# A change to a kernel

A Trainium2 kernel in raw Bass. Each change is traced through the code before it is run; then its result is given, and at the end why.

## The inputs

From the reference program:

~~~python
kernel_name = 'mk_adaln_ffn_d1_seqx_r4_4c2e21'
~~~

The reference program's inputs, by name, type and shape:

~~~text
x: float32 [8, 512, 256]
itok_B_0_6: int32 [8]
L0_cond_down_w: float32 [8, 256, 128]
L0_cond_down_b: float32 [8, 128]
L0_cond_up_w: float32 [8, 128, 256]
L0_cond_up_b: float32 [8, 256]
L0_cond_ln_g: float32 [8, 256]
L0_cond_ln_b: float32 [8, 256]
L0_ffn_w_gate: float32 [768, 256]
L0_ffn_w_up: float32 [768, 256]
L0_ffn_w_down: float32 [256, 768]
~~~

## The kernel

This version passes the check below. Lines that stand in the diff are not repeated here, as marked.

~~~python
from contextlib import ExitStack
import concourse.bass as bass
from concourse import mybir
P = 128
F32 = mybir.dt.float32
I16 = mybir.dt.int16
I32 = mybir.dt.int32
ALU = mybir.AluOpType
ACT = mybir.ActivationFunctionType
AX = mybir.AxisListType
BLOCK = 32
W_QMAX = 7.0
A_QMAX = 32767.0
TINY = 1e-12
LN_EPS = 1e-5
SIG_STEPS = 65536.0
INT_ROUND = 1.5 * 2.0 ** 23
def adaln_ffn_kernel(nc, x, profile, down_w, down_b, up_w, up_b, ln_g, ln_b, w_gate, w_up, w_down, out):
    T, S, H = x.shape
    NPROF, _, K = down_w.shape
    I = w_gate.shape[0]
    Q = S // P
    HC, IC = H // P, I // P
    NPAIR = IC // 2
    TE = HC * S
    TI = IC * S
# ... lines 27 to 32 stand in the diff
    spill = nc.dram_tensor("up_spill", [KEEP, P, TI], F32, kind="Internal").ap()
    with ExitStack() as ctx:
        def sb(name, shape, dt=F32):
# ... lines 36 to 46 stand in the diff
        NPC = 1 + 2 * HC
        pcols = sb("pcols", [P, NPC, T])
        ids = sb("ids", [NPROF, T], I32)
        hot = sb("hot", [NPROF, T])
        prof_i = sb("prof_i", [NPROF, 1], I32)
        prof = sb("prof", [NPROF, 1])
        sc = sb("sc", [P, 32])
        mx = sb("mx", [P, 3 * T])
        mx2 = sb("mx2", [P, 2 * T])
        pm = sb("pm", [P, 2])
        row = sb("row", [1, 2])
# ... lines 58 to 71 stand in the diff
        xs = [cut(gbuf, TE) for _ in range(T)]
        wd = [cut(gbuf, HC * K) for _ in range(T)]
        wu = [cut(gbuf, H) for _ in range(T)]
        bu = [cut(gbuf, H) for _ in range(T)]
        xT = [cut(gbuf, TE) for _ in range(2)]
        xb = [cut(gbuf, TE) for _ in range(2)]
        ys = [cut(gbuf, TE) for _ in range(2)]
        yn = [cut(gbuf, TE) for _ in range(2)]
        zT = [cut(gbuf, S) for _ in range(2)]
        prows = cut(gbuf, K + 2 * H)[0:NPROF, :]
# ... lines 82 to 88 stand in the diff
        at[0] = CQ
# ... lines 90 to 102 stand in the diff
        wnat_in = [sem(f"wnat_in{m}") for m in range(3)]
        const_ok, hot_ok = sem("const_ok"), sem("hot_ok")
        pcol_ps, pcol_sb = sem("pcol_ps"), sem("pcol_sb")
        xT_ps, xT_sb, z_ps, z_sb, y_ps, y_sb = (sem(n) for n in ("xT_ps", "xT_sb", "z_ps", "z_sb", "y_ps", "y_sb"))
        xb_ok, stat_ok, mv_ok, var_ok, rstd_ok, yn_ok = (sem(n) for n in ("xb_ok", "stat_ok", "mv_ok", "var_ok", "rstd_ok", "yn_ok"))
        c_ps, c_sb, cmax_ok = sem("c_ps"), sem("c_sb"), sem("cmax_ok")
        wamax_ok, wscale_ok, wint_ok, wdeq_ok, wT_ps, wT_sb = (
            sem(n) for n in ("wamax_ok", "wscale_ok", "wint_ok", "wdeq_ok", "wT_ps", "wT_sb"))
        max_ok, maxT_ps, max_row, max_bc = (sem(n) for n in ("max_ok", "maxT_ps", "max_row", "max_bc"))
        calc = sem("calc")
        cround, cq_ok = sem("cround"), sem("cq_ok")
# ... lines 114 to 124 stand in the diff
        turns = [[(1, wuT, 0, 8, 6)], [(1, wuT, 8, 12, 6), (2, wdT, 0, 4, 7)], [(2, wdT, 4, 12, 6)]]
        NTURN = len(turns)
        assert IC * HC == 12
        S_C, INV_C, S_G, K_G, S_U, K_U, S_H, K_H, S_HU, S_O, K_O, S_GS, TMP = range(13)
        def col(k):
            return sc[:, k:k + 1]
        ctx.enter_context(nc.allow_non_contiguous_dma(reason="rows of biases"))
        block = ctx.enter_context(nc.Block())
        @block.sync
        def _(sp):
            sp.dma_start(ids[:, :], profile.rearrange("(a t) -> a t", a=1).to_broadcast([NPROF, T])).then_inc(ids_in, 16)
            sp.dma_start(xs[0], x_t[0]).then_inc(x_in[0], 16)
            sp.dma_start(prows[:, 0:K], down_b).then_inc(prow_in, 16)
            sp.dma_start(prows[:, K:K + H], ln_g).then_inc(prow_in, 16)
            sp.dma_start(prows[:, K + H:K + 2 * H], ln_b).then_inc(prow_in, 16)
            sp.wait_ge(ids_in, 16)
            for t in range(T):
                r = sp.value_load(ids[0:1, t:t + 1], min_val=0, max_val=NPROF - 1)
                sp.dma_start(wd[t].rearrange("p (c k) -> p c k", c=HC),
                             down_w[bass.ds(r, 1), :, :].rearrange("a (c p) k -> p (a c) k", p=P)).then_inc(w_in[t], 16)
                sp.dma_start(wu[t], up_w[bass.ds(r, 1), :, :].rearrange("a k h -> k (a h)")).then_inc(w_in[t], 16)
# ... lines 146 to 152 stand in the diff
            for n in range(KEEP):
                sp.wait_ge(pair_sb, 3 + NPAIR * (T + 1 + n))
# ... lines 155 to 173 stand in the diff
                sp.wait_ge(o_sb, T - 2 + s + 1)
                sp.dma_start(out_t[T - 2 + s], ot[s]).then_inc(stored[s], 16)
            for s in range(2):
                sp.wait_ge(stored[s], 16 * (T // 2))
        @block.gpsimd
        def _(pool):
            pool.memset(ident[:, :], 0.0).then_inc(const_ok, 1)
            pool.wait_ge(const_ok, 1)
            pool.affine_select(out=ident[:, :], in_=ident[:, :], compare_op=ALU.not_equal, fill=1.0, base=0,
                               pattern=[[-1, P]], channel_multiplier=1).then_inc(const_ok, 1)
            pool.memset(ones[:, :], 1.0).then_inc(const_ok, 1)
            pool.memset(half_neg[:, :], -0.5).then_inc(const_ok, 1)
            pool.iota(prof_i[:, :], pattern=[[0, 1]], base=0, channel_multiplier=1).then_inc(const_ok, 1)
            def add_bias(t):
                pool.wait_ge(x_in[t], 16)
                pool.wait_ge(w_in[t], 48)
                if t >= 2:
                    pool.wait_ge(y_sb, t - 1)
                pool.tensor_tensor(xb[t % 2].rearrange("p (q h) -> p q h", q=Q),
                                   xs[t].rearrange("p (q h) -> p q h", q=Q),
                                   bu[t].rearrange("p (a h) -> p a h", a=1).to_broadcast([P, Q, H]),
                                   ALU.add).then_inc(xb_ok, 1)
            def quantise_weight(m):
                pool.wait_ge(wscale_ok, m + 1)
# ... lines 198 to 208 stand in the diff
            for t in range(T):
                pool.wait_ge(var_ok, t + 1)
# ... lines 211 to 230 stand in the diff
                act.wait_ge(xT_ps, t + 1)
                if t >= 2:
                    act.wait_ge(z_ps, t - 1)
                act.activation(xT[t % 2], ps[:, 0:HC, :], ACT.Copy).then_inc(xT_sb, 1)
            def relu_z(t):
                act.wait_ge(z_ps, t + 1)
                if t >= 2:
                    act.wait_ge(y_ps, t - 1)
                act.activation(zT[t % 2], ps[:, 2, :], ACT.Relu, bias=pcols[:, 0, t:t + 1]).then_inc(z_sb, 1)
            def scale_c(t):
                act.wait_ge(c_ps, t + 1)
                for c in range(HC):
                    act.activation(ubuf[:, TE * t + S * c:TE * t + S * (c + 1)], ps[:, 5 + c, :], ACT.Identity,
                                   scale=pcols[:, 1 + c, t:t + 1], bias=pcols[:, 1 + HC + c, t:t + 1]).then_inc(c_sb, 1)
            copy_xT(0)
            act.wait_ge(pcol_ps, 1)
            act.activation(pcols[:, :, :], ps[:, 7, 0:NPC * T].rearrange("p (n t) -> p n t", t=T), ACT.Copy).then_inc(pcol_sb, 1)
            act.wait_ge(pcol_sb, 1)
            for t in range(T):
                if t + 1 < T:
                    copy_xT(t + 1)
                relu_z(t)
                if t >= 2:
                    scale_c(t - 2)
            for t in range(T - 2, T):
                scale_c(t)
            def copy_weights(r):
                act.wait_ge(wT_ps, r + 2)
                for _, wT, lo, hi, bank in turns[r]:
                    banks = (hi - lo) // 4
                    act.activation(wT[:, P * lo:P * hi], ps[:, bank:bank + banks, :].rearrange("p b n -> p (b n)"),
                                   ACT.Copy).then_inc(wT_sb, 1)
            def copy_gate(t):
# ... lines 264 to 270 stand in the diff
                act.activation(wgT[:, 4 * P * b:4 * P * (b + 1)], ps[:, b, :], ACT.Copy).then_inc(pair_sb, 1)
            with act.Fori(0, T - NTURN) as t:
                copy_gate(t)
            for r in range(NTURN):
# ... lines 275 to 310 stand in the diff
            with act.Fori(1, T // 2) as k:
                for s in range(2):
                    act.wait_ge(o_ps, 2 * k + s - 1)
                    widen(k, s)
        @block.vector
        def _(dve):
            count = [0]
            def small(ins):
                count[0] += 1
                ins.then_inc(calc, 1)
                dve.wait_ge(calc, count[0])
            def reduce_abs(o, i):
                return dve.tensor_reduce(o, i, AX.X, ALU.max, apply_absolute_value=True)
            rounds = [0]
            def global_max(sources):
                rounds[0] += 1
                for k, s in enumerate(sources):
                    small(dve.reduce_max(pm[:, k:k + 1], s, AX.X))
                dve.sem_inc(max_ok, 1)
                dve.wait_ge(maxT_ps, rounds[0])
                n = len(sources)
                dve.tensor_reduce(row[:, 0:n], ps[0:1, 7, 0:n * P].rearrange("a (n p) -> a n p", p=P), AX.X,
# ... lines 333 to 338 stand in the diff
            dve.tensor_scalar(hot[:, :], ids[:, :], prof[:, 0:1], None, ALU.is_equal).then_inc(hot_ok, 1)
            def weight_scales(m):
                dve.wait_ge(wnat_in[m], 16)
                reduce_abs(wscale[:, m, 1, :], wnat[m].rearrange("p (n b) -> p n b", b=BLOCK)).then_inc(wamax_ok, 1)
# ... lines 343 to 355 stand in the diff
                dve.wait_ge(y_sb, t + 1)
                for q in range(Q):
                    dve.bn_stats(stats[:, s, q, :], ys[s][:, H * q:H * (q + 1)]).then_inc(stat_ok, 1)
                for q in range(Q):
                    dve.wait_ge(stat_ok, Q * t + q + 1)
                    ins = dve.bn_aggr(mv[:, s, q, :], stats[:, s, q, :])
                ins.then_inc(mv_ok, 1)
                dve.wait_ge(mv_ok, t + 1)
                dve.tensor_scalar(rstd[:, s, :], mv[:, s, :, 1], LN_EPS, None, ALU.add).then_inc(var_ok, 1)
                if t >= 2:
                    take_cmax(t - 2)
                dve.wait_ge(rstd_ok, t + 1)
                if t >= 2:
                    dve.wait_ge(c_ps, t - 1)
                for q in range(Q):
                    ins = dve.tensor_scalar(yn[s][:, H * q:H * (q + 1)], ys[s][:, H * q:H * (q + 1)],
                                            mv[:, s, q, 0:1], rstd[:, s, q:q + 1], ALU.subtract, ALU.mult)
                ins.then_inc(yn_ok, 1)
            for t in range(T - 2, T):
                take_cmax(t)
            dve.wait_ge(cmax_ok, T)
            cmax, = global_max([mx[:, 0:T]])
            small(dve.tensor_scalar(col(S_C), cmax, 1.0 / A_QMAX, TINY, ALU.mult, ALU.max))
            small(dve.reciprocal(col(INV_C), col(S_C)))
            with dve.Fori(0, T) as t:
                ct = ubuf[:, bass.ds(TE * t, TE)]
                dve.tensor_scalar(ct, ct, col(INV_C), INT_ROUND, ALU.mult, ALU.add).then_inc(cround, 1)
                dve.wait_ge(cround, t + 1)
                dve.tensor_scalar(ct, ct, INT_ROUND, None, ALU.subtract).then_inc(cq_ok, 1)
            for m in (1, 2):
                weight_scales(m)
            with dve.Fori(0, T) as t:
# ... lines 388 to 446 stand in the diff
                dve.wait_ge(xr_in[s], 16 * k + 16)
                if wait_stored:
# ... lines 449 to 454 stand in the diff
                dve.wait_ge(oq32_ok, 2 * s + 2)
                round_product(2 + s, s)
                add_residual(0, s, wait_stored=False)
            with dve.Fori(1, T // 2 - 1) as k:
                for s in range(2):
                    dve.wait_ge(oq32_ok, 4 * k + 2 * s + 2)
                    round_product(2 * k + 2 + s, s)
                    add_residual(k, s)
            for s in range(2):
                add_residual(T // 2 - 1, s)
        @block.tensor
        def _(pe):
            pe.wait_ge(const_ok, 5)
            def transpose_x(t):
                pe.wait_ge(x_in[t], 16)
                if t >= 1:
                    pe.wait_ge(xT_sb, t)
                for c in range(HC):
                    for q in range(Q):
                        ins = pe.transpose(ps[:, c, P * q:P * (q + 1)], xs[t][:, H * q + P * c:H * q + P * (c + 1)], ident[:, :])
                ins.then_inc(xT_ps, 1)
            def project_down(t):
                pe.wait_ge(w_in[t], 48)
                pe.wait_ge(xT_sb, t + 1)
                if t >= 1:
                    pe.wait_ge(z_sb, t)
                for c in range(HC):
                    ins = pe.matmul(ps[:, 2, :], wd[t][:, K * c:K * (c + 1)], xT[t % 2][:, S * c:S * (c + 1)],
                                    start=c == 0, stop=c == HC - 1)
                ins.then_inc(z_ps, 1)
            def project_up(t):
                pe.wait_ge(z_sb, t + 1)
                if t >= 1:
                    pe.wait_ge(y_sb, t)
                for q in range(Q):
                    ins = pe.matmul(ps[:, 3 + q // 2, H * (q % 2):H * (q % 2 + 1)], zT[t % 2][:, P * q:P * (q + 1)],
                                    wu[t], start=True, stop=True)
                ins.then_inc(y_ps, 1)
            def transpose_y(t):
                pe.wait_ge(yn_ok, t + 1)
                if t >= 1:
                    pe.wait_ge(c_sb, HC * t)
                for c in range(HC):
                    for q in range(Q):
                        ins = pe.transpose(ps[:, 5 + c, P * q:P * (q + 1)], yn[t % 2][:, H * q + P * c:H * q + P * (c + 1)], ident[:, :])
                ins.then_inc(c_ps, 1)
            transpose_x(0)
            pe.wait_ge(prow_in, 48)
            pe.wait_ge(hot_ok, 1)
            for n in range(NPC):
                ins = pe.matmul(ps[:, 7, T * n:T * (n + 1)], prows[:, P * n:P * (n + 1)], hot[:, :], start=True, stop=True)
            ins.then_inc(pcol_ps, 1)
            for t in range(T):
                if t + 1 < T:
                    transpose_x(t + 1)
                project_down(t)
                project_up(t)
                if t >= 2:
                    transpose_y(t - 2)
            for t in range(T - 2, T):
                transpose_y(t)
            def turn_weight(m, lo, hi, bank):
                pe.wait_ge(wdeq_ok, m + 1)
                for n in range(lo, hi):
                    if m < 2:
                        c, j = n // IC, n % IC
                        src = wdeq[m][:, H * j + P * c:H * j + P * (c + 1)]
                    else:
                        j, c = n // HC, n % HC
                        src = wdeq[m][:, I * c + P * j:I * c + P * (j + 1)]
                    ins = pe.transpose(ps[:, bank + (n - lo) // 4, P * ((n - lo) % 4):P * ((n - lo) % 4 + 1)], src, ident[:, :])
                return ins
            turn_weight(0, 0, IC * HC, 0).then_inc(wT_ps, 1)
            rounds = [0]
            def spread_max(n):
                rounds[0] += 1
                pe.wait_ge(max_ok, rounds[0])
                for k in range(n):
                    ins = pe.transpose(ps[0:1, 7, P * k:P * (k + 1)], pm[:, k:k + 1], ident[:, :])
                ins.then_inc(maxT_ps, 1)
                pe.wait_ge(max_row, rounds[0])
                pe.matmul(ps[:, 7, 256:256 + n], ones[:, :], row[:, 0:n], start=True, stop=True).then_inc(max_bc, 1)
            spread_max(1)
            pe.wait_ge(pair_sb, 3)
            def project(wT, position, counted, pairs=range(NPAIR)):
                for q in pairs:
                    pe.wait_ge(pair_sb, NPAIR * counted + q + 1)
                    for j in (2 * q, 2 * q + 1):
                        for c in range(HC):
                            ins = pe.matmul(ps[:, j, :], wT[:, I * c + P * j:I * c + P * (j + 1)],
                                            ubuf[:, bass.ds(TE * position + S * c, S)], start=c == 0, stop=c == HC - 1)
                    ins.then_inc(pair_ps, 1)
            with pe.Fori(0, T - NTURN) as t:
                pe.wait_ge(cq_ok, t + 1)
                project(wgT, t, t)
            copied = 0
            for r in range(NTURN):
                if r:
                    pe.wait_ge(wT_sb, copied)
                for m, _, lo, hi, bank in turns[r]:
                    ins = turn_weight(m, lo, hi, bank)
                    copied += 1
                ins.then_inc(wT_ps, 1)
                pe.wait_ge(cq_ok, T - NTURN + r + 1)
                project(wgT, T - NTURN + r, T - NTURN + r)
            pe.wait_ge(wT_sb, copied)
            project(wuT, KEEP, T, range(1))
            spread_max(1)
# ... lines 563 to 571 stand in the diff
                for q in range(Q):
                    for j in range(IC):
                        ins = pe.matmul(ps[:, 2 * s + q // 2, H * (q % 2):H * (q % 2 + 1)],
                                        oq32[s][:, S * j + P * q:S * j + P * (q + 1)],
                                        wdT[:, H * j:H * (j + 1)], start=j == 0, stop=j == IC - 1)
                ins.then_inc(o_ps, 1)
            pe.wait_ge(pair_sb, 3 + 2 * T * NPAIR)
            for s in range(2):
                project_out(0, s)
            with pe.Fori(1, T // 2) as k:
                for s in range(2):
                    pe.wait_ge(o_sb, 2 * k + s - 1)
                    project_out(k, s)
_INS = ["x", "itok_B_0_6", "L0_cond_down_w", "L0_cond_down_b", "L0_cond_up_w", "L0_cond_up_b", "L0_cond_ln_g",
        "L0_cond_ln_b", "L0_ffn_w_gate", "L0_ffn_w_up", "L0_ffn_w_down"]
def kernel(**inputs):
    import numpy as np
    import concourse.bacc as bacc
    from concourse import mybir as mb
    from concourse.bass_utils import run_bass_kernel_spmd
    nc = bacc.Bacc("TRN2", target_bir_lowering=False, num_devices=1)
    arrays, args = {}, []
    for name in _INS:
        a = np.ascontiguousarray(inputs[name])
        arrays[f"in_{name}"] = a
        args.append(nc.dram_tensor(f"in_{name}", a.shape, mb.dt.from_np(a.dtype), kind="ExternalInput").ap())
    shape = inputs["x"].shape
    args.append(nc.dram_tensor("out_0", shape, mb.dt.float32, kind="ExternalOutput").ap())
    adaln_ffn_kernel(nc, *args)
    r = run_bass_kernel_spmd(nc, [arrays], core_ids=[0])
    return r.results[0]["out_0"]
~~~

## The check

Each version is built for the chip and then run in the instruction-level simulator with its race detector on. The run must end, and the outputs must be finite and agree with the reference within bounds. A version can fail by a data race, a semaphore race, a deadlock, NaN or inf, wrong values, a read of memory that it has not written, or a refusal by the build. The simulator fills memory that was never written with NaN and refuses most reads of bytes that still belong to an earlier tile.

## Change 1, to the kernel above

~~~diff
--- before.py
+++ after.py
@@ -27,6 +27,7 @@
     HALF = TI // 2
     WN = HC * I
     KEEP = T // 2
+    UPS_BESIDE_GATE, HABS_BESIDE_UP = 19, 4
     assert S == 512 and K == P and IC % 2 == 0 and T % 4 == 0 and Q % 2 == 0
     x_t = x.rearrange("t (p q) h -> t p (q h)", q=Q)
     out_t = out.rearrange("t (p q) h -> t p (q h)", q=Q)
@@ -36,11 +37,11 @@
             return ctx.enter_context(nc.sbuf_tensor(name, shape, dt))
         def sem(name):
             return ctx.enter_context(nc.semaphore(name))
-        gbuf = sb("gbuf", [P, HALF + T * TI])
+        gbuf = sb("gbuf", [P, (T + 1) * TI])
+        wgT = gbuf[:, 0:WN]
         CQ = T * TE
         UQ0 = CQ - HALF
         ubuf = sb("ubuf", [P, CQ + KEEP * TI])
-        wgT = sb("wgT", [P, WN])
         wuT = sb("wuT", [P, WN])
         wdT = sb("wdT", [P, WN])
         gint = sb("gint", [P, 2, HALF], I16)
@@ -58,14 +59,20 @@
         ones = sb("ones", [1, P])
         ident = sb("ident", [P, P])
         ps = ctx.enter_context(nc.psum_tensor("ps", [P, 8, 512], F32))
-        hq16 = gbuf[:, 0:T * HALF].bitcast(I16)
+        h16 = gbuf[:, 0:T * TI].bitcast(I16)
         uq16 = ubuf[:, UQ0:UQ0 + T * HALF].bitcast(I16)
+        def hq(t, half):
+            return h16[:, bass.ds(2 * TI * t + HALF * half, HALF)]
+        def habs(t):
+            return h16[:, 2 * TI * t + TI:2 * TI * (t + 1)]
+        def freed(t):
+            return gbuf[:, TI * t + HALF:TI * (t + 1)]
         def gtile(t, half=None):
-            o = HALF + TI * t
+            o = TI * t + TI
             return gbuf[:, bass.ds(o, TI)] if half is None else gbuf[:, bass.ds(o + HALF * half, HALF)]
         def uslot(s):
             return ubuf[:, bass.ds(CQ + TI * s, TI)]
-        at = [0]
+        at = [WN]
         def cut(buf, n):
             at[0] += n
             return buf[:, at[0] - n:at[0]]
@@ -82,7 +89,7 @@
         NB = WN // BLOCK
         wscale = cut(gbuf, 3 * 2 * NB).rearrange("p (m k n) -> p m k n", m=3, k=2)
         stats = cut(gbuf, 2 * Q * 6).rearrange("p (s q n) -> p s q n", s=2, q=Q)
-        assert at[0] <= HALF + T * TI
+        assert at[0] <= (T + 1) * TI
         mv = sb("mv", [P, 2, Q, 2])
         rstd = sb("rstd", [P, 2, Q])
         half_neg = sb("half_neg", [P, Q])
@@ -90,13 +97,14 @@
         wnat = [cut(ubuf, WN) for _ in range(3)]
         wdeq = [cut(ubuf, WN) for _ in range(3)]
         assert at[0] <= CQ + KEEP * TI
-        base = HALF + KEEP * TI
-        oq32 = [gbuf[:, base + TI * s:base + TI * (s + 1)] for s in range(2)]
-        oq16 = [gbuf[:, base + 2 * TI + HALF * s:base + 2 * TI + HALF * (s + 1)].bitcast(I16) for s in range(2)]
-        xr = [gbuf[:, base + 3 * TI + TE * s:base + 3 * TI + TE * (s + 1)] for s in range(2)]
-        ot = [ubuf[:, TE * s:TE * (s + 1)] for s in range(2)]
-        prod = [wgT[:, :], wuT[:, :]]
         assert HALF == WN
+        turn16 = [wuT[:, :].bitcast(I16), gint[:, :, :].rearrange("p a n -> p (a n)")]
+        oq32 = [ubuf[:, TI * s:TI * (s + 1)] for s in range(2)]
+        xr = [freed(T - 4 + s)[:, 0:TE] for s in range(2)]
+        ot = [freed(T - 2 + s)[:, 0:TE] for s in range(2)]
+        assert 2 * TI <= UQ0 and TE <= HALF
+        back = [[ubuf[:, 0:TI]], [ubuf[:, TI:2 * TI]], [freed(0), freed(1)], [freed(2), freed(3)]]
+        assert T - KEEP == len(back)
         ids_in, prow_in = sem("ids_in"), sem("prow_in")
         x_in = [sem(f"x_in{t}") for t in range(T)]
         w_in = [sem(f"w_in{t}") for t in range(T)]
@@ -114,11 +122,11 @@
         pair_ps = sem("pair_ps")
         pair_sb = sem("pair_sb")
         gmax_ok, umax_ok, hmax_ok = sem("gmax_ok"), sem("umax_ok"), sem("hmax_ok")
-        kg_ok, khu_ok, ko_ok = sem("kg_ok"), sem("khu_ok"), sem("ko_ok")
+        kg_ok, kh_ok, ku_ok = sem("kg_ok"), sem("kh_ok"), sem("ku_ok")
         gint_ok, sig_ok, sigq_ok, h_ok = (sem(n) for n in ("gint_ok", "sig_ok", "sigq_ok", "h_ok"))
         spilled = sem("spilled")
         reload = [sem(f"reload{i}") for i in range(T - KEEP)]
-        hq_ok, uq_ok, prod_ok, omax_ok = (sem(n) for n in ("hq_ok", "uq_ok", "prod_ok", "omax_ok"))
+        hq_ok, habs_ok, uq_ok, uabs_ok, omax_ok = (sem(n) for n in ("hq_ok", "habs_ok", "uq_ok", "uabs_ok", "omax_ok"))
         oq16_ok, oq32_ok, o_ps, o_sb = (sem(n) for n in ("oq16_ok", "oq32_ok", "o_ps", "o_sb"))
         xr_in = [sem(f"xr_in{s}") for s in range(2)]
         stored = [sem(f"stored{s}") for s in range(2)]
@@ -146,7 +154,7 @@
                 sp.dma_start(bu[t], up_b[bass.ds(r, 1), :].to_broadcast([P, H])).then_inc(w_in[t], 16)
                 if t + 1 < T:
                     sp.dma_start(xs[t + 1], x_t[t + 1]).then_inc(x_in[t + 1], 16)
-                for m, (after, w) in enumerate(((2, w_gate), (T - 2, w_up), (T - 1, w_down))):
+                for m, (after, w) in enumerate(((0, w_gate), (T - 2, w_up), (T - 1, w_down))):
                     if t == after:
                         sp.dma_start(wnat[m].rearrange("p (c k) -> p c k", k=w.shape[1]),
                                      w.rearrange("(c p) k -> p c k", p=P)).then_inc(wnat_in[m], 16)
@@ -155,19 +163,19 @@
                 sp.dma_start(spill[n], uslot(n)).then_inc(spilled, 16)
                 sp.wait_ge(spilled, 16 * n + 16)
             sp.wait_ge(pair_ps, 2 * T * NPAIR)
-            sp.dma_start(ubuf[:, 0:TI], spill[0]).then_inc(reload[0], 16)
-            sp.dma_start(ubuf[:, TI:2 * TI], spill[1]).then_inc(reload[1], 16)
-            sp.wait_ge(uq_ok, KEEP)
-            sp.dma_start(uslot(KEEP - 1), spill[2]).then_inc(reload[2], 16)
-            sp.wait_ge(hq_ok, KEEP + 1)
-            sp.dma_start(gtile(KEEP), spill[3]).then_inc(reload[3], 16)
-            sp.wait_ge(hq_ok, T)
+            for i, places in enumerate(back):
+                if len(places) > 1:
+                    sp.wait_ge(omax_ok, 2 * (i - 1))
+                for k, place in enumerate(places):
+                    n = TI // len(places)
+                    sp.dma_start(place, spill[i][:, n * k:n * (k + 1)]).then_inc(reload[i], 16)
+            sp.wait_ge(omax_ok, T - 2)
             for s in range(2):
                 sp.dma_start(xr[s], x_t[s]).then_inc(xr_in[s], 16)
             with sp.Fori(0, T // 2 - 1) as k:
                 for s in range(2):
                     sp.wait_ge(o_sb, 2 * k + s + 1)
-                    sp.wait_ge(hq_ok, T)
+                    sp.wait_ge(omax_ok, T)
                     sp.dma_start(out_t[bass.ds(2 * k + s, 1)].rearrange("a p n -> p (a n)"), ot[s]).then_inc(stored[s], 16)
                     sp.dma_start(xr[s], x_t[bass.ds(2 * k + 2 + s, 1)].rearrange("a p n -> p (a n)")).then_inc(xr_in[s], 16)
             for s in range(2):
@@ -198,11 +206,11 @@
                 wide, fine = (v.rearrange("p (n b) -> p n b", b=BLOCK) for v in (wnat[m], wdeq[m]))
                 s, inv = (wscale[:, m, k, :].rearrange("p (n a) -> p n a", a=1).to_broadcast([P, NB, BLOCK]) for k in (0, 1))
                 pool.tensor_tensor(fine, wide, inv, ALU.mult).then_inc(wint_ok, 1)
-                pool.wait_ge(wint_ok, 3 * m + 1)
+                pool.wait_ge(wint_ok, 3 * m - 2)
                 pool.tensor_scalar(wdeq[m], wdeq[m], 1.0, INT_ROUND, ALU.mult, ALU.add).then_inc(wint_ok, 1)
-                pool.wait_ge(wint_ok, 3 * m + 2)
+                pool.wait_ge(wint_ok, 3 * m - 1)
                 pool.tensor_scalar(wdeq[m], wdeq[m], -INT_ROUND, 1.0, ALU.add, ALU.mult).then_inc(wint_ok, 1)
-                pool.wait_ge(wint_ok, 3 * m + 3)
+                pool.wait_ge(wint_ok, 3 * m)
                 pool.tensor_tensor(fine, fine, s, ALU.mult).then_inc(wdeq_ok, 1)
             add_bias(0)
             add_bias(1)
@@ -211,20 +219,34 @@
                 pool.tensor_tensor(rstd[:, t % 2, :], rstd[:, t % 2, :], half_neg[:, :], ALU.pow).then_inc(rstd_ok, 1)
                 if t + 2 < T:
                     add_bias(t + 2)
-                if t == 4:
-                    quantise_weight(0)
             quantise_weight(1)
             quantise_weight(2)
             for n in range(2 * T):
                 pool.wait_ge(sig_ok, n + 1)
                 g = gtile(n // 2, n % 2)
                 pool.tensor_scalar(g.bitcast(I32), g, SIG_STEPS, 0.0, ALU.mult, ALU.add).then_inc(sigq_ok, 1)
-            pool.wait_ge(khu_ok, 1)
+            pool.wait_ge(kh_ok, 1)
             for t in range(T):
                 if t:
                     pool.wait_ge(hq_ok, t)
-                pool.tensor_scalar(hq16[:, TI * t:TI * (t + 1)], gtile(t), col(K_H), 1.0, ALU.mult, ALU.mult)\
+                    pool.wait_ge(habs_ok, t)
+                pool.tensor_scalar(h16[:, 2 * TI * t:2 * TI * t + TI], gtile(t), col(K_H), 1.0, ALU.mult, ALU.mult)\
                     .then_inc(hq_ok, 1)
+            pool.wait_ge(ku_ok, 1)
+            done = 0
+            for t in range(T):
+                if t >= KEEP:
+                    pool.wait_ge(reload[t - KEEP], 16 * len(back[t - KEEP]))
+                if t:
+                    pool.wait_ge(uq_ok, done)
+                    pool.wait_ge(uabs_ok, done)
+                at_ = 0
+                for src in ([uslot(t)] if t < KEEP else back[t - KEEP]):
+                    n = src.shape[1]
+                    pool.tensor_scalar(uq16[:, TI * t + at_:TI * t + at_ + n], src, col(K_U), 1.0, ALU.mult, ALU.mult)\
+                        .then_inc(uq_ok, 1)
+                    at_ += n
+                    done += 1
         @block.scalar
         def _(act):
             def copy_xT(t):
@@ -264,7 +286,7 @@
                 for q in range(NPAIR):
                     act.wait_ge(pair_ps, NPAIR * t + q + 1)
                     act.wait_ge(max_bc, 1)
-                    act.activation(gbuf[:, bass.ds(HALF + TI * t + 2 * S * q, 2 * S)], ps[:, 2 * q:2 * q + 2, :],
+                    act.activation(gbuf[:, bass.ds(TI + TI * t + 2 * S * q, 2 * S)], ps[:, 2 * q:2 * q + 2, :],
                                    ACT.Copy).then_inc(pair_sb, 1)
             act.wait_ge(wT_ps, 1)
             for b in range(NPAIR):
@@ -275,36 +297,61 @@
                 copy_weights(r)
                 copy_gate(T - NTURN + r)
             act.wait_ge(kg_ok, 1)
-            for part in range(2):
-                with act.Fori(0, KEEP) as n:
-                    k = n + part * KEEP
-                    def copy_up(q):
-                        act.wait_ge(pair_ps, NPAIR * (T + k) + q + 1)
-                        act.wait_ge(kg_ok, 1)
-                        act.activation(ubuf[:, bass.ds(CQ + TI * n + 2 * S * q, 2 * S)], ps[:, 2 * q:2 * q + 2, :],
-                                       ACT.Copy).then_inc(pair_sb, 1)
-                    for h in range(2):
-                        act.wait_ge(h_ok, 2 * k + h + 1)
-                        act.activation(gint[:, h, :], gtile(k, h), ACT.Copy, scale=col(K_G)).then_inc(gint_ok, 1)
-                        if part and not h:
-                            act.wait_ge(spilled, 16 * n + 16)
-                            act.wait_ge(umax_ok, NPAIR * (n + 1))
-                        act.wait_ge(gint_ok, 2 * k + h + 1)
-                        copy_up(h)
-                        act.activation(gtile(k, h), gint[:, h, :], ACT.Sigmoid, scale=col(S_G)).then_inc(sig_ok, 1)
-                    copy_up(2)
-            act.wait_ge(khu_ok, 1)
-            with act.Fori(0, KEEP) as t:
-                act.activation(uq16[:, bass.ds(TI * t, TI)], uslot(t), ACT.Copy, scale=col(K_U)).then_inc(uq_ok, 1)
-                act.wait_ge(uq_ok, t + 1)
-            for i, src in enumerate((ubuf[:, 0:TI], ubuf[:, TI:2 * TI], uslot(KEEP - 1), gtile(KEEP))):
-                act.wait_ge(reload[i], 16)
-                act.wait_ge(uq_ok, KEEP + i)
-                act.activation(uq16[:, TI * (KEEP + i):TI * (KEEP + i + 1)], src, ACT.Copy, scale=col(K_U)).then_inc(uq_ok, 1)
+            def copy_up(n):
+                k, q = n // NPAIR, n % NPAIR
+                act.wait_ge(pair_ps, NPAIR * T + n + 1)
+                if k >= KEEP and q == 0:
+                    act.wait_ge(spilled, 16 * (k - KEEP + 1))
+                    act.wait_ge(umax_ok, NPAIR * (k - KEEP + 1))
+                o = CQ + TI * (k % KEEP) + 2 * S * q
+                act.activation(ubuf[:, o:o + 2 * S], ps[:, 2 * q:2 * q + 2, :], ACT.Copy).then_inc(pair_sb, 1)
+            def gate_int(g):
+                act.wait_ge(h_ok, g + 1)
+                act.activation(gint[:, g % 2, :], gtile(g // 2, g % 2), ACT.Copy, scale=col(K_G)).then_inc(gint_ok, 1)
+            def gate_sigmoid(g):
+                act.wait_ge(gint_ok, g + 1)
+                act.activation(gtile(g // 2, g % 2), gint[:, g % 2, :], ACT.Sigmoid, scale=col(S_G)).then_inc(sig_ok, 1)
+            def abs_h(t):
+                if t == 0:
+                    act.wait_ge(kh_ok, 1)
+                else:
+                    act.wait_ge(hq_ok, t)
+                    act.wait_ge(habs_ok, t)
+                act.activation(habs(t), gtile(t), ACT.Abs, scale=col(K_H)).then_inc(habs_ok, 1)
+            ups = 0
+            for g in range(2 * T):
+                gate_int(g)
+                while ups < (g + 1) * UPS_BESIDE_GATE // (2 * T):
+                    copy_up(ups)
+                    ups += 1
+                gate_sigmoid(g)
+            heads = 0
+            while ups < T * NPAIR:
+                copy_up(ups)
+                ups += 1
+                if ups >= T * NPAIR - HABS_BESIDE_UP + 1:
+                    abs_h(heads)
+                    heads += 1
+            done = 0
+            for t in range(T):
+                if t == 0:
+                    act.wait_ge(ku_ok, 1)
+                if t >= KEEP:
+                    act.wait_ge(reload[t - KEEP], 16 * len(back[t - KEEP]))
+                if t >= 2:
+                    act.wait_ge(omax_ok, t - 1)
+                at_ = 0
+                for src in ([uslot(t)] if t < KEEP else back[t - KEEP]):
+                    n = src.shape[1]
+                    act.activation(turn16[t % 2][:, at_:at_ + n], src, ACT.Abs, scale=col(K_U)).then_inc(uabs_ok, 1)
+                    at_ += n
+                if heads < T:
+                    abs_h(heads)
+                    heads += 1
             def widen(k, s):
                 for h in range(2):
                     act.wait_ge(oq16_ok, 4 * k + 2 * s + h + 1)
-                    act.activation(oq32[s][:, HALF * h:HALF * (h + 1)], oq16[s][:, HALF * h:HALF * (h + 1)],
+                    act.activation(oq32[s][:, HALF * h:HALF * (h + 1)], turn16[s][:, HALF * h:HALF * (h + 1)],
                                    ACT.Copy).then_inc(oq32_ok, 1)
             for s in range(2):
                 widen(0, s)
@@ -333,6 +380,15 @@
                                   ALU.max).then_inc(max_row, 1)
                 dve.wait_ge(max_bc, rounds[0])
                 return [ps[:, 7, 256 + k:257 + k] for k in range(n)]
+            def scale_factor(maximum, unit, s_, k_, last=None):
+                small(dve.tensor_scalar(col(TMP), maximum, col(unit), 1.0 / A_QMAX, ALU.mult, ALU.mult))
+                small(dve.tensor_scalar(col(s_), col(TMP), TINY, None, ALU.max))
+                small(dve.reciprocal(col(TMP), col(s_)))
+                ins = dve.tensor_scalar(col(k_), col(TMP), col(unit), None, ALU.mult)
+                if last is None:
+                    small(ins)
+                else:
+                    ins.then_inc(last, 1)
             dve.wait_ge(const_ok, 5)
             dve.wait_ge(ids_in, 16)
             small(dve.tensor_copy(prof[:, :], prof_i[:, :]))
@@ -343,13 +399,17 @@
                 dve.wait_ge(wamax_ok, m + 1)
                 small(dve.tensor_scalar(wscale[:, m, 0, :], wscale[:, m, 1, :], 1.0 / W_QMAX, TINY, ALU.mult, ALU.max))
                 dve.reciprocal(wscale[:, m, 1, :], wscale[:, m, 0, :]).then_inc(wscale_ok, 1)
+            weight_scales(0)
+            dve.wait_ge(wscale_ok, 1)
+            wide, whole, fine = (v.rearrange("p (n b) -> p n b", b=BLOCK) for v in (wnat[0], gint[:, 0, :], wdeq[0]))
+            ws, winv = (wscale[:, 0, k, :].rearrange("p (n a) -> p n a", a=1).to_broadcast([P, NB, BLOCK]) for k in (0, 1))
+            small(dve.tensor_tensor(whole, wide, winv, ALU.mult))
+            dve.tensor_tensor(fine, whole, ws, ALU.mult).then_inc(wdeq_ok, 1)
             def take_cmax(t):
                 dve.wait_ge(c_sb, HC * (t + 1))
                 reduce_abs(mx[:, t:t + 1], ubuf[:, TE * t:TE * (t + 1)]).then_inc(cmax_ok, 1)
             for t in range(T):
                 s = t % 2
-                if t == 4:
-                    weight_scales(0)
                 dve.wait_ge(y_ps, t + 1)
                 dve.wait_ge(xb_ok, t + 1)
                 dve.tensor_tensor(ys[s], ps[:, 3:5, :].rearrange("p a n -> p (a n)"), xb[s], ALU.add).then_inc(y_sb, 1)
@@ -388,59 +448,55 @@
                 for q in range(NPAIR):
                     dve.wait_ge(pair_sb, 3 + NPAIR * t + q + 1)
                     reduce_abs(mx[:, bass.ds(NPAIR * t + q, 1)],
-                               gbuf[:, bass.ds(HALF + TI * t + 2 * S * q, 2 * S)]).then_inc(gmax_ok, 1)
+                               gbuf[:, bass.ds(TI + TI * t + 2 * S * q, 2 * S)]).then_inc(gmax_ok, 1)
             dve.wait_ge(gmax_ok, NPAIR * T)
             gmax, = global_max([mx[:, 0:NPAIR * T]])
-            small(dve.tensor_scalar(col(TMP), gmax, col(S_C), 1.0 / A_QMAX, ALU.mult, ALU.mult))
-            small(dve.tensor_scalar(col(S_G), col(TMP), TINY, None, ALU.max))
-            small(dve.reciprocal(col(TMP), col(S_G)))
-            dve.tensor_scalar(col(K_G), col(TMP), col(S_C), None, ALU.mult).then_inc(kg_ok, 1)
+            scale_factor(gmax, S_C, S_G, K_G, kg_ok)
             dve.sem_inc(h_ok, 2)
-            for part in range(2):
-                with dve.Fori(0, KEEP) as n:
-                    k = n + part * KEEP
+            def take_umax(k, slot):
+                for q in range(NPAIR):
+                    dve.wait_ge(pair_sb, 3 + NPAIR * (T + k) + q + 1)
+                    reduce_abs(mx[:, bass.ds(NPAIR * k + q, 1)],
+                               ubuf[:, bass.ds(CQ + TI * slot + 2 * S * q, 2 * S)]).then_inc(umax_ok, 1)
+            with dve.Fori(0, T // 2) as i:
+                for m in range(2):
                     for h in range(2):
-                        g = gtile(k, h)
-                        dve.wait_ge(sigq_ok, 2 * k + h + 1)
+                        g = gtile(2 * i + m, h)
+                        dve.wait_ge(sigq_ok, 4 * i + 2 * m + h + 1)
                         dve.scalar_tensor_tensor(g, g.bitcast(I32), SIG_STEPS - 1.0, gint[:, h, :], ALU.min, ALU.mult)\
                            .then_inc(h_ok, 1)
-                        dve.wait_ge(h_ok, 2 * k + h + 3)
-                        reduce_abs(mx2[:, bass.ds(2 * k + h, 1)], g).then_inc(hmax_ok, 1)
-                    for q in range(NPAIR):
-                        dve.wait_ge(pair_sb, 3 + NPAIR * (T + k) + q + 1)
-                        reduce_abs(mx[:, bass.ds(NPAIR * k + q, 1)],
-                                   ubuf[:, bass.ds(CQ + TI * n + 2 * S * q, 2 * S)]).then_inc(umax_ok, 1)
+                    for h in range(2):
+                        dve.wait_ge(h_ok, 4 * i + 2 * m + h + 3)
+                        reduce_abs(mx2[:, bass.ds(4 * i + 2 * m + h, 1)], gtile(2 * i + m, h)).then_inc(hmax_ok, 1)
+                take_umax(i, i)
             dve.wait_ge(hmax_ok, 2 * T)
+            small(dve.tensor_scalar(col(S_GS), col(S_G), 1.0 / SIG_STEPS, None, ALU.mult))
+            hmax, = global_max([mx2[:, 0:2 * T]])
+            scale_factor(hmax, S_GS, S_H, K_H, kh_ok)
+            with dve.Fori(KEEP, T) as k:
+                take_umax(k, k - KEEP)
             dve.wait_ge(umax_ok, NPAIR * T)
-            hmax, umax = global_max([mx2[:, 0:2 * T], mx[:, 0:NPAIR * T]])
-            small(dve.tensor_scalar(col(S_GS), col(S_G), 1.0 / SIG_STEPS, None, ALU.mult))
-            for mxp, unit, s_, k_ in ((hmax, S_GS, S_H, K_H), (umax, S_C, S_U, K_U)):
-                small(dve.tensor_scalar(col(TMP), mxp, col(unit), 1.0 / A_QMAX, ALU.mult, ALU.mult))
-                small(dve.tensor_scalar(col(s_), col(TMP), TINY, None, ALU.max))
-                small(dve.reciprocal(col(TMP), col(s_)))
-                small(dve.tensor_scalar(col(k_), col(TMP), col(unit), None, ALU.mult))
-            dve.sem_inc(khu_ok, 1)
-            with dve.Fori(0, T) as t:
-                dve.wait_ge(hq_ok, t + 1)
-                dve.wait_ge(uq_ok, t + 1)
-                for h in range(2):
-                    o = TI * t + HALF * h
-                    dve.tensor_tensor(prod[h], hq16[:, bass.ds(o, HALF)], uq16[:, bass.ds(o, HALF)], ALU.mult)\
-                       .then_inc(prod_ok, 1)
-                    dve.wait_ge(prod_ok, 2 * t + h + 1)
-                    reduce_abs(mx[:, bass.ds(2 * t + h, 1)], prod[h]).then_inc(omax_ok, 1)
-            dve.wait_ge(omax_ok, 2 * T)
-            omax, = global_max([mx[:, 0:2 * T]])
+            umax, = global_max([mx[:, 0:NPAIR * T]])
+            scale_factor(umax, S_C, S_U, K_U, ku_ok)
+            pieces = 0
+            for t in range(T):
+                pieces += 1 if t < KEEP else len(back[t - KEEP])
+                dve.wait_ge(habs_ok, t + 1)
+                dve.wait_ge(uabs_ok, pieces)
+                if t >= 1:
+                    dve.wait_ge(omax_ok, t)
+                dve.tensor_tensor_reduce(out=ps[:, 0:IC, :].rearrange("p b n -> p (b n)"), in0=habs(t), in1=turn16[t % 2],
+                                         scale=1.0, scalar=0.0, op0=ALU.mult, op1=ALU.max,
+                                         accum_out=mx2[:, t:t + 1]).then_inc(omax_ok, 1)
+            dve.wait_ge(omax_ok, T)
             small(dve.tensor_scalar(col(S_HU), col(S_H), col(S_U), None, ALU.mult))
-            small(dve.tensor_scalar(col(TMP), omax, col(S_HU), 1.0 / A_QMAX, ALU.mult, ALU.mult))
-            small(dve.tensor_scalar(col(S_O), col(TMP), TINY, None, ALU.max))
-            small(dve.reciprocal(col(TMP), col(S_O)))
-            small(dve.tensor_scalar(col(K_O), col(TMP), col(S_HU), None, ALU.mult))
+            omax, = global_max([mx2[:, 0:T]])
+            scale_factor(omax, S_HU, S_O, K_O)
             def round_product(t, s):
                 for h in range(2):
-                    o = TI * t + HALF * h
-                    dve.scalar_tensor_tensor(oq16[s][:, HALF * h:HALF * (h + 1)], hq16[:, bass.ds(o, HALF)], col(K_O),
-                                             uq16[:, bass.ds(o, HALF)], ALU.mult, ALU.mult).then_inc(oq16_ok, 1)
+                    dve.scalar_tensor_tensor(turn16[s][:, HALF * h:HALF * (h + 1)], hq(t, h), col(K_O),
+                                             uq16[:, bass.ds(TI * t + HALF * h, HALF)], ALU.mult, ALU.mult)\
+                       .then_inc(oq16_ok, 1)
             def add_residual(k, s, wait_stored=True):
                 t = 2 * k + s
                 dve.wait_ge(o_ps, t + 1)
@@ -449,6 +505,8 @@
                     dve.wait_ge(stored[s], 16 * k)
                 dve.scalar_tensor_tensor(ot[s], ps[:, 2 * s:2 * s + 2, :].rearrange("p a n -> p (a n)"), col(S_O),
                                          xr[s], ALU.mult, ALU.add).then_inc(o_sb, 1)
+            dve.wait_ge(hq_ok, T)
+            dve.wait_ge(uq_ok, pieces)
             for s in range(2):
                 round_product(s, s)
             for s in range(2):
@@ -563,9 +621,12 @@
             project(wuT, KEEP, T, range(1, NPAIR))
             with pe.Fori(1, KEEP) as n:
                 project(wuT, KEEP + n, T + n)
-            with pe.Fori(0, KEEP) as n:
+            with pe.Fori(0, KEEP - 1) as n:
                 project(wuT, n, T + KEEP + n)
-            spread_max(2)
+            project(wuT, KEEP - 1, 2 * T - 1, range(1))
+            spread_max(1)
+            project(wuT, KEEP - 1, 2 * T - 1, range(1, NPAIR))
+            spread_max(1)
             spread_max(1)
             def project_out(k, s):
                 pe.wait_ge(oq32_ok, 4 * k + 2 * s + 2)
~~~

### Trace

1. The diff, in order.
 - Constants 19 and 4 are added.
 - `gbuf` grows to (T+1)*TI and `wgT` moves into `gbuf[:, 0:WN]`.
 - `h16`, `hq`, `habs`, `freed` and a shifted `gtile` are new; `at` starts at WN.
 - `turn16`, `oq32`, `xr`, `ot` and `back` get new places.
 - Semaphores `kh_ok`, `ku_ok`, `habs_ok`, `uabs_ok` are new.
 - SP: `w_gate` loads at t=0; reloads and xr wait on `omax_ok`.
 - Pool: weight 0 is dropped, `wint_ok` renumbered, hq re-placed, uq added.
 - ACT: unrolled gate/up interleave, `abs_h`, Abs of u, widen from `turn16`.
 - DVE: `scale_factor`, weight 0, split hmax/umax, `tensor_tensor_reduce` into banks 0-5.
 - PE: `spread_max(2)` becomes two rounds around the last projection.

2. Shapes. `T - KEEP == len(back)` gives T=8, KEEP=4. S=512, IC*HC=12 and HALF=WN give IC=6, HC=2, H=256, I=768, TE=1024, TI=3072, HALF=1536, NPAIR=3, CQ=8192, UQ0=6656. `gbuf` was 26112 words plus `wgT` 1536; it is now 27648, so the space is unchanged. The cuts are 8192+2048*3+2048*4+1024+640+288+48=24528; starting at 1536 they end at 26064, which fits.

3. Does a gate copy overwrite `wscale` early? `wscale` is at words 25728-26016, inside gtile(7) (24576-27648). `copy_gate(7)` follows `copy_weights(2)`, whose `wT_ps` comes after PE waited `wdeq_ok` 3. All scale reads are done. `wgT` at 0-1536 meets no cut.

4. Weight 0 on DVE: `weight_scales(0)` waits `wnat_in[0]`, then `wscale_ok` 1; the integer goes to `gint[:, 0, :]`, `small` waits, and the product increments `wdeq_ok`. Could Pool's increment satisfy PE's wait for 1? Pool needs `wscale_ok` 2, which DVE issues after `cmax`'s `max_bc`; PE gives that after `turn_weight(0)`. No. For m=1 the `wint_ok` waits are 1,2,3 and for m=2 they are 4,5,6, matching the increments. The rounding to I16 replaces INT_ROUND; the passing code already uses I16 stores for rounding, and values stay within 7.

5. Gate loop. `h_ok` starts at 2. `gate_int(g)` waits g+1, meaning products 0..g-2 are done, so `gint[g%2]` is free. DVE product 4i+2m+h waits the matching `sigq_ok`, then its reduce waits `h_ok` index+3: 3 for the first, 18 for the last. Total is 2+16=18. Matches.

6. Can the interleave deadlock? Copies after gate g total floor((g+1)*19/16): 1 at g=0, 3 at g=2, 7 at g=5, 9 at g=7, 13 at g=10, 16 at g=13, 19 at g=15. `take_umax(0)` needs copies 0-2, issued by g=2, before products 4 on; `take_umax(1)` needs copy 5 (g=5); `take_umax(3)` needs copy 11 (g=10). In the other direction, copy 12 at g=10 needs `umax_ok` 3 (after product 3), copy 15 at g=13 needs 6 (after product 7), copy 18 at g=15 needs 9 (after product 11), and copy 21 needs 12 after product 15, whose sigmoid is already issued. SP spills need only `pair_sb`. No cycle.

7. PE tail: `project(wuT, 3, 15, range(1))` waits `pair_sb` 46 = 3+24+19, which is copy 18. Then comes the hmax round. ACT runs copies 19 and 20, then `abs_h(0)` on `kh_ok`. DVE gives `kh_ok` before `take_umax(4..7)`, and PE reaches this round without copy 21. Afterwards copy 21 and `abs_h(1)` go, PE pairs 1,2 release copies 22 and 23 with `abs_h(2..3)`, and then comes umax. Rounds are cmax, gmax, hmax, umax, omax: five on each side. Bank 7 is rewritten only after `max_ok`, following DVE's waited reads of the earlier maximum.

8. h placement. hq(t) is words 3072t..+1536 and habs(t) the next 1536, both in gtile(t-1). Pool and ACT each wait `hq_ok` t and `habs_ok` t, so both readers of gtile(t-1) are done. For t=0 the words are `wgT` and old inputs, dead by `kh_ok`. Pool hq(7) needs abs_h(6), issued at ACT t=2 after `omax_ok` 1; that needs only `habs_ok` 1 and `uabs_ok` 1. No loop through Pool.

9. u placement. uq(t) is words 6656+1536t. t=0 takes dead c data (`ku_ok` implies all projections copied). t=1,2 take slot 0; t=3,4 slot 1; t=5,6 slot 2; t=7 the first half of slot 3. Pool waits `uq_ok` and `uabs_ok` at done (1 for t=1, 6 for t=6, 8 for t=7), so each slot has been read by both engines. Pieces total 10 and DVE's final wait is 10.

10. Reloads. `back[0]`, `back[1]` fill 0-6144 after `pair_ps` 48, below 6656. `back[2]` writes freed(0), freed(1) after `omax_ok` 2; `back[3]` freed(2), freed(3) after 4. Each two-part reload waits for 32, all of its increments; the Trainium skill's DMA page says only the full count means landed data, so a partial count is not used. `xr` in freed(4), freed(5) waits `omax_ok` 6; `ot` in freed(6), freed(7) is written after DVE waits 8. Token order: spill[0..3] holds positions 4..7, agreeing with `back[t-KEEP]`.

11. `turn16[0]` is wuT, dead after umax; `turn16[1]` is gint, dead after the products. ACT at t>=2 waits `omax_ok` t-1, so the reduce of t-2 has read it. In the last phase the `oq32_ok` waits guard rewriting, and `oq32` over 0-6144 follows DVE's `uq_ok` 10, so Pool has read `back[0]` and `back[1]`.

12. Legality of the reduce: two I16 SBUF inputs from partition 0, F32 output of 3072 elements over banks 0-5, maximum into `mx2[:, t]`. The PSUM page of the Trainium skill allows VectorE 4-byte writes there. Is another engine in those banks? `umax` waited for every ACT copy; PE touches only bank 7 until `oq32_ok`. Successive reduces wait `omax_ok`. Nonnegative inputs make seed 0.0 harmless, and Abs commutes with symmetric rounding, so the maximum equals that of |hq*uq|. `mx2`'s hmax values were consumed before.

13. Scales: K_G, K_H and K_U increment on the writing instruction and readers wait on them; S_GS is waited before hmax's factor; S_HU precedes `scale_factor(omax, ...)`. TMP reuse is separated by waited DVE operations.

14. Weighing: no count, overlay or order was found broken. The riskiest new access is the DMA reload into freed(0..3) beside live hq halves, closed by `sp.wait_ge(omax_ok, 2 * (i - 1))` with exact half boundaries. Remaining doubt lies in the builder's handling of `tensor_tensor_reduce`. The forecast is a pass.

Verdict before the run: it passes the check (chance of passing: 82 in 100).

### Result

The version passed the check.

## Why change 1 passed

A near version failed with a data race:

~~~text
RaceCondition: Single-core race (core 0)
WRITE(ps) without proper synchronization with prior op WRITE(ps) which is DVE instruction #253, but this WRITE is only synchronized with DVE instructions through #252.
Prior Instruction I-1382 : DVE TENSOR_TENSOR_REDUCE_MULT_MAX wait:S[uabs_ok]>=1 out=[dt.float32@ps_set:[[4096, 128], [1, 3072]], dt.float32@mx2_set:[[16, 128], [1, 1]]] in=[dt.int16@gbuf_set+3072:[[55296, 128], [1, 3072]], dt.int16@wuT_set:[[3072, 128], [1, 3072]], 0, 1] isa_opcode=174 verify=True op_name=TENSOR_TENSOR_REDUCE_MULT_MAX rd1_en=True subdim=0 shape=CustomDveShape.TTSS imm2=0.0 row=1 perf_max=0 stateful=False 
[cut]
~~~

From that version to this one:

~~~diff
--- before.py
+++ after.py
@@ -211,5 +211,5 @@
                 pool.wait_ge(wint_ok, 3 * m - 1)
                 pool.tensor_scalar(wdeq[m], wdeq[m], -INT_ROUND, 1.0, ALU.add, ALU.mult).then_inc(wint_ok, 1)
-                pool.wait_ge(wint_ok, 3 * m )
+                pool.wait_ge(wint_ok, 3 * m)
                 pool.tensor_tensor(fine, fine, s, ALU.mult).then_inc(wdeq_ok, 1)
             add_bias(0)
@@ -484,4 +484,6 @@
                 dve.wait_ge(habs_ok, t + 1)
                 dve.wait_ge(uabs_ok, pieces)
+                if t >= 1:
+                    dve.wait_ge(omax_ok, t)
                 dve.tensor_tensor_reduce(out=ps[:, 0:IC, :].rearrange("p b n -> p (b n)"), in0=habs(t), in1=turn16[t % 2],
                                          scale=1.0, scalar=0.0, op0=ALU.mult, op1=ALU.max,
~~~

The place most easily broken is the new run of `tensor_tensor_reduce` instructions. All eight write the same product area, `ps[:, 0:IC, :]`, 3072 words over banks 0 to 5, while only `mx2[:, t:t + 1]` changes.

`habs_ok` and `uabs_ok` order each reduce behind ACT, which produces its inputs. They do not order it behind the previous reduce. The line that does is `dve.wait_ge(omax_ok, t)` under `if t >= 1`: every reduce increments `omax_ok`, so reduce t starts only after t of them have completed.

The near version lacks exactly that wait. Its message names the prior write as DVE #253, with `wait:S[uabs_ok]>=1`, input `gbuf` +3072 and `wuT`: this is the t=0 reduce. The later write to `ps` was synchronised only through #252. It is not printed, but is likely the t=1 reduce.

The deciding rule comes from the message: two DVE writes to the same bytes need a completion wait or an explicit drain between them, and queue order is not accepted. The Trainium skill's VectorE page states a same-engine hazard for read-after-write, not for this write-after-write. The printed code never reads these products from `ps`, so harm on a chip from the missing wait is doubtful; not run.

The trace in hindsight. Step 12 decided it: "Successive reduces wait `omax_ok`" names the ordering whose absence stopped the near version, though it gives it one sentence and does not say that all eight reduces share one output area. Step 14 ranked the reload into `freed(0..3)` as riskier; that access holds, since `omax_ok` reaches 2 and 4 only after the abs halves have been read. The recounts agree: cuts end at 26064, copies after the gate loop are 19, pieces are 10, `pair_sb` is 46, and maximum rounds are five. The pass settles the doubt in step 14 about the builder accepting `tensor_tensor_reduce`, and shows that the checker found no deadlock in the interleave of steps 6 and 7.

To carry over. When a change makes successive VectorE instructions write a scratch output to the same PSUM area, check for a wait or an explicit drain that covers the previous one's completion, even if nothing reads the scratch; the checker demands such an order for write after write.
